# A change to a kernel

A Trainium2 kernel in raw Bass. Each change is traced through the code before it is run; then its result is given, and at the end why.

## The inputs

From the reference program:

~~~python
kernel_name = 'mk_dlrm_tower_d1_rec_r8_a3cba7'
~~~

The reference program's inputs, by name, type and shape:

~~~text
dense_ctx: float32 [2048, 16]
ids: int32 [2048, 32]
tbl_0: float32 [1000, 64]
tbl_1: float32 [12500, 64]
tbl_2: float32 [125000, 64]
tbl_3: float32 [1250, 64]
tbl_4: float32 [12500, 64]
tbl_5: float32 [1250, 64]
tbl_6: float32 [1250, 64]
tbl_7: float32 [1000, 64]
tbl_8: float32 [1000, 64]
tbl_9: float32 [1250, 64]
tbl_10: float32 [12500, 64]
tbl_11: float32 [1250, 64]
tbl_12: float32 [125000, 64]
tbl_13: float32 [1000, 64]
tbl_14: float32 [125000, 64]
tbl_15: float32 [1000, 64]
tbl_16: float32 [1250, 64]
tbl_17: float32 [1250, 64]
tbl_18: float32 [1000, 64]
tbl_19: float32 [1000, 64]
tbl_20: float32 [1000, 64]
tbl_21: float32 [1250, 64]
tbl_22: float32 [1250, 64]
tbl_23: float32 [12500, 64]
tbl_24: float32 [1000, 64]
tbl_25: float32 [1250, 64]
tbl_26: float32 [1000, 64]
tbl_27: float32 [1000, 64]
tbl_28: float32 [12500, 64]
tbl_29: float32 [12500, 64]
tbl_30: float32 [1000, 64]
tbl_31: float32 [1250, 64]
W_top1: float32 [512, 512]
b_top1: float32 [512]
W_top2: float32 [512, 256]
b_top2: float32 [256]
W_top3: float32 [256, 1]
~~~

## The kernel

This version passes the check below.

~~~python
from contextlib import ExitStack
import concourse.bass as bass
import numpy as np
from concourse import mybir
P = 128
BATCH, FIELDS, DIM = 2048, 32, 64
VOCAB = [1000, 12500, 125000, 1250, 12500, 1250, 1250, 1000, 1000, 1250, 12500, 1250, 125000, 1000, 125000, 1000,
         1250, 1250, 1000, 1000, 1000, 1250, 1250, 12500, 1000, 1250, 1000, 1000, 12500, 12500, 1000, 1250]
GATHERED = [f for v in (125000, 12500) for f in range(FIELDS) if VOCAB[f] == v]
SMALL = [f for v in (1250, 1000) for f in range(FIELDS) if VOCAB[f] == v]
NG = len(GATHERED)
SCANNED = GATHERED[-1]
SCAN_ROWS = VOCAB[SCANNED] // 125
FIRST_SCANNED = 2
DENSE = 16
PAIRS = [(i, j) for i in range(FIELDS - 1) for j in range(i + 1, FIELDS)]
H1, H2 = 512, 256
CHUNKS = BATCH // P
TILE_CHUNKS = 2
TB = TILE_CHUNKS * P
TILES = BATCH // TB
TURNS = TILES // 2
PACKS, STRIPS = 6, 4
SLOTS = PACKS * STRIPS
STRIP = P // STRIPS
BLOCKS = 125
ROWS = [10, 10, 8, 8]
RMAX = max(ROWS)
PARTS = 3
TABLE = []
for vocab in (1250, 1000):
    own = [f for f in SMALL if VOCAB[f] == vocab]
    TABLE += own + [None] * (SLOTS // 2 - len(own))
PAIRS_OF_PACKS = PACKS // 2
NUMBERS = SLOTS * BATCH // P
HALF = SLOTS // 2 * TB
PLACE = {f: n for n, f in enumerate(GATHERED + SMALL)}
SUMROWS = PARTS * FIELDS
KT = H1 // P
NT2 = H2 // P
PAIR_ROWS_LAST = len(PAIRS) - (KT - 1) * P
GATHERS = NG * TILE_CHUNKS
GROUPS = 3
PER_GROUP = GATHERS // GROUPS
LATER_GATHERS = GATHERS - TILE_CHUNKS
LATER_LAST = PER_GROUP - TILE_CHUNKS
BROADCASTS = STRIPS + STRIPS
SCAN_CHUNKS = 4
SCAN_PIECES = [(0, 112), (112, 13)]
ROUND = 12582912.0
BF16_ONE = np.uint16(0x3F80)
def constants():
    sum_rows = np.zeros((P, PACKS, SUMROWS))
    row_in_block = np.full(P, -1.0)
    for g in range(STRIPS):
        for part in range(PARTS):
            for r in range(ROWS[g]):
                p = g * STRIP + part * RMAX + r
                row_in_block[p] = r
                for q in range(PACKS):
                    if TABLE[g * PACKS + q] is not None:
                        sum_rows[p, q, part * FIELDS + PLACE[TABLE[g * PACKS + q]]] = 1
    pair = np.zeros((P, KT, 2, P))
    for n, ij in enumerate(PAIRS):
        for side in range(2):
            for part in range(PARTS):
                pair[part * FIELDS + PLACE[ij[side]], n // P, side, n % P] = 1
    scan = np.zeros((P, PARTS, SUMROWS))
    for part in range(PARTS):
        scan[:SCAN_ROWS, part, part * FIELDS + PLACE[SCANNED]] = 1
    ones = np.concatenate([scan.reshape(P, -1), sum_rows.reshape(P, -1), pair.reshape(P, -1), np.eye(P)], axis=1)
    rows = np.repeat([ROWS[0], ROWS[-1]], P // 2)
    counters = np.stack([np.arange(P), row_in_block, 1.0 / rows, -rows], axis=1).astype(np.float32)
    return ones.astype(np.uint16) * BF16_ONE, counters
def dlrm_tower(nc, ids_rows, ids_slots, ids_scan, dense_t, small_tables, tables, W1, b1, W2, b2, W3, ones, counters, out):
    fp32, bf16, i32 = mybir.dt.float32, mybir.dt.bfloat16, mybir.dt.int32
    small = mybir.dt.uint8
    ALU, ACT, AX = mybir.AluOpType, mybir.ActivationFunctionType, mybir.AxisListType
    ctx = ExitStack()
    with ctx:
        def sb(name, shape, dt):
            return ctx.enter_context(nc.sbuf_tensor(name, shape, dt))
        def pb(name):
            return ctx.enter_context(nc.psum_tensor(name, [P, 512], fp32))
        def sem(name):
            return ctx.enter_context(nc.semaphore(name))
        ones_sb = sb("ones_sb", list(ones.shape), bf16)
        ends = np.cumsum([PARTS * SUMROWS, PACKS * SUMROWS, KT * 2 * P, P]).tolist()
        sel_scan = ones_sb[0:SCAN_ROWS, 0:ends[0]].rearrange("p (k m) -> p k m", k=PARTS)
        sel_rows = ones_sb[:, ends[0]:ends[1]].rearrange("p (q m) -> p q m", q=PACKS)
        sel_pair = ones_sb[0:SUMROWS, ends[1]:ends[2]].rearrange("p (k s m) -> p k s m", k=KT, s=2)
        ident = ones_sb[:, ends[2]:ends[3]]
        count_sb = sb("count_sb", [P, 4], fp32)
        block_of_p, row_of_p, inverse_of_p, minus_rows_of_p = [count_sb[:, n:n + 1] for n in range(4)]
        W1_sb = sb("W1_sb", [P, KT, H1], fp32)
        W2_sb = sb("W2_sb", [P, KT, H2], fp32)
        W3_sb = sb("W3_sb", [P, NT2], fp32)
        b1_sb = sb("b1_sb", [P, KT], fp32)
        b2_sb = sb("b2_sb", [P, NT2], fp32)
        rows = sb("rows", [P, PACKS, sum(ROWS) * DIM], fp32)
        sums = sb("sums", [P, SLOTS, RMAX], fp32)
        rest = sb("rest", [P, 2, SLOTS, RMAX], fp32)
        sum_parts = sb("sum_parts", [P, SLOTS, STRIP], bf16)
        number = sb("number", [P, NUMBERS], i32)
        scaled = sb("scaled", [P, NUMBERS], fp32)
        block = sb("block", [P, NUMBERS], fp32)
        block_small = sb("block_small", [P, NUMBERS], small)
        row_small = sb("row_small", [P, NUMBERS], small)
        scan_rows = rows[:, 0:3, :].rearrange("p q n -> p (q n)")[:, 0:SCAN_ROWS * DIM]
        scan_sums = sb("scan_sums", [P, SCAN_ROWS], fp32)
        scan_rest = sb("scan_rest", [P, 2, SCAN_ROWS], fp32)
        scan_parts = sb("scan_parts", [P, PARTS, SCAN_ROWS], bf16)
        scan_number = sb("scan_number", [P, CHUNKS], i32)
        scan_scaled = sb("scan_scaled", [P, CHUNKS], fp32)
        scan_block = sb("scan_block", [P, CHUNKS], fp32)
        scan_small = sb("scan_small", [P, 2, CHUNKS], small)
        scan_dram = nc.dram_tensor("scan_dram", [2, BATCH], small).ap()
        scan_all = sb("scan_all", [P, 2, BATCH], small)
        scan_onehot = sb("scan_onehot", [P, 2, TB], bf16)
        scan_picked = sb("scan_picked", [P, 2, PARTS, TB], bf16)
        blocks_dram = nc.dram_tensor("blocks_dram", [2, TILES, HALF], small).ap()
        row_dram = nc.dram_tensor("row_dram", [2, TILES, HALF], small).ap()
        index = sb("index", [P, CHUNKS, FIELDS], i32)
        block_all = sb("block_all", [P, 2, SLOTS * TB], small)
        row_all = sb("row_all", [P, 2, PACKS, TB], small)
        onehot = sb("onehot", [P, 2, SLOTS, TB], bf16)
        picked = sb("picked", [P, 2, PACKS, TB], bf16)
        gathered = sb("gathered", [P, 2, GATHERS, DIM], fp32)
        gsum = sb("gsum", [P, 2, NG, TILE_CHUNKS], fp32)
        grest = sb("grest", [P, 2, 2, NG, TILE_CHUNKS], fp32)
        gparts = sb("gparts", [P, 2, TILE_CHUNKS, PARTS, FIELDS], bf16)
        sums_t = sb("sums_t", [SUMROWS, 2, TB], bf16)
        right = sb("right", [P, 2, 2, TB], fp32)
        z = sb("z", [P, 2, KT, TB], fp32)
        h1 = sb("h1", [P, KT, TB], fp32)
        h2 = sb("h2", [P, NT2, TB], fp32)
        y_all = sb("y_all", [P, CHUNKS], fp32)
        ps_look = [pb("ps_look0"), pb("ps_look1")]
        ps_s = pb("ps_s")
        ps_left, ps_right = pb("ps_left"), pb("ps_right")
        ps_h1 = [pb("ps_h1a"), pb("ps_h1b")]
        ps_h2 = pb("ps_h2")
        ps_sum = ps_s[0:SUMROWS, 0:TB]
        ps_second = [ps_h2[:, 0:TB], ps_h1[0][:, 0:TB]]
        ps_y = ps_h1[1][:, 0:TILE_CHUNKS]
        ids_in = sem("ids_in")
        const_in = sem("const_in")
        count_in = sem("count_in")
        first_weights_in = sem("first_weights_in")
        weights_in = sem("weights_in")
        bias_in = sem("bias_in")
        table_in = [sem(f"table_in{s}") for s in range(SLOTS)]
        blocks_found = sem("blocks_found")
        blocks_stored = sem("blocks_stored")
        broadcast_in = [sem(f"broadcast_in{b}") for b in range(2)]
        index_in = sem("index_in")
        dense_in = [sem(f"dense_in{b}") for b in range(2)]
        gather_in = [[sem(f"gather_in{b}{g}") for g in range(GROUPS)] for b in range(2)]
        dve_step = sem("dve_step")
        tables_split = sem("tables_split")
        onehot_built = sem("onehot_built")
        looked_up = sem("looked_up")
        row_picked = sem("row_picked")
        gather_summed = sem("gather_summed")
        scan_table_in = [sem(f"scan_table_in{k}") for k in range(SCAN_CHUNKS)]
        scan_numbers_in = sem("scan_numbers_in")
        scan_split = sem("scan_split")
        scan_onehot_built = sem("scan_onehot_built")
        scan_looked_up = sem("scan_looked_up")
        scan_row_picked = sem("scan_row_picked")
        gather_split = sem("gather_split")
        sums_in_psum = sem("sums_in_psum")
        sums_copied = sem("sums_copied")
        pairs_in_psum = sem("pairs_in_psum")
        right_copied = sem("right_copied")
        z_ready = sem("z_ready")
        h1_in_psum = sem("h1_in_psum")
        h1_ready = sem("h1_ready")
        h2_in_psum = sem("h2_in_psum")
        h2_ready = sem("h2_ready")
        y_in_psum = sem("y_in_psum")
        y_free = sem("y_free")
        out_written = sem("out_written")
        def slots_of(q):
            return [s for s in range(q, SLOTS, PACKS) if TABLE[s] is not None]
        def columns(s):
            g = s // PACKS
            return slice(sum(ROWS[:g]) * DIM, sum(ROWS[:g + 1]) * DIM)
        def load_pack(eng, q):
            for s in slots_of(q):
                eng.dma_start(rows[:, q, columns(s)], small_tables[q, :, columns(s)]).then_inc(table_in[s], 16)
        bl = ctx.enter_context(nc.Block())
        @bl.sync
        def _(sp):
            W = PACKS * TB
            def load_tile(t, b):
                for g in range(STRIPS):
                    sp.dma_start(block_all[:, b, g * W:(g + 1) * W],
                                 blocks_dram[g // 2, bass.ds(t, 1), g % 2 * W:(g % 2 + 1) * W].broadcast_to([P, W])
                                 ).then_inc(broadcast_in[b], 16)
            def load_rows(t, b):
                for g in range(STRIPS):
                    sp.dma_start(row_all[g * STRIP:(g + 1) * STRIP, b, :, :].rearrange("p q n -> p (q n)"),
                                 row_dram[g // 2, bass.ds(t, 1), g % 2 * W:(g % 2 + 1) * W].broadcast_to([STRIP, W])
                                 ).then_inc(broadcast_in[b], 16)
            def load_dense(t, b):
                sp.dma_start(z[PAIR_ROWS_LAST:P, b, KT - 1, :], dense_t[bass.ds(t, 1), :, :].rearrange("o d n -> (o d) n")
                             ).then_inc(dense_in[b], 16)
            sp.dma_start(number[:, :], ids_slots).then_inc(ids_in, 16)
            sp.dma_start(scan_number[:, :], ids_scan).then_inc(ids_in, 16)
            sp.dma_start(count_sb[:, :], counters).then_inc(count_in, 16)
            sp.dma_start(index[:, :, :], ids_rows).then_inc(index_in, 16)
            load_pack(sp, 0)
            sp.wait_ge(blocks_found, 4)
            sp.dma_start(blocks_dram.rearrange("h t n -> (h t n)").rearrange("(p x) -> p x", p=P), block_small[:, :]
                         ).then_inc(blocks_stored, 16)
            sp.dma_start(row_dram.rearrange("h t n -> (h t n)").rearrange("(p x) -> p x", p=P), row_small[:, :]
                         ).then_inc(blocks_stored, 16)
            sp.dma_start(scan_dram.rearrange("s (p x) -> p s x", p=P),
                         scan_small[:, :, :]).then_inc(blocks_stored, 16)
            load_pack(sp, 1)
            sp.wait_ge(blocks_stored, 48)
            load_tile(0, 0)
            load_rows(0, 0)
            for q in range(2, PACKS):
                load_pack(sp, q)
            sp.dma_start(ones_sb[:, :], ones.bitcast(bf16)).then_inc(const_in, 16)
            load_dense(0, 0)
            for k in range(KT):
                sp.dma_start(W1_sb[:, k, :], W1[k * P:(k + 1) * P, :]).then_inc(first_weights_in, 16)
            load_tile(1, 1)
            load_rows(1, 1)
            sp.dma_start(scan_all[:, :, :], scan_dram.rearrange("(o s) n -> o s n", o=1).broadcast_to([P, 2, BATCH])
                         ).then_inc(scan_numbers_in, 16)
            load_dense(1, 1)
            sp.dma_start(b1_sb[:, :], b1).then_inc(bias_in, 16)
            sp.dma_start(b2_sb[:, :], b2).then_inc(bias_in, 16)
            sp.dma_start(W3_sb[:, :], W3).then_inc(weights_in, 16)
            sp.dma_start(W2_sb[:, :, :], W2.rearrange("(k p) n -> p k n", p=P)).then_inc(weights_in, 16)
            with sp.Fori(0, TURNS - 1) as turn:
                for b in range(2):
                    t = turn * 2 + b
                    sp.wait_ge(onehot_built, t + 1)
                    load_tile(t + 2, b)
                    sp.wait_ge(row_picked, t * PAIRS_OF_PACKS + PAIRS_OF_PACKS)
                    load_rows(t + 2, b)
                    sp.wait_ge(h1_in_psum, t * 2 + 2)
                    load_dense(t + 2, b)
            sp.wait_ge(y_free, TILES + 1)
            sp.dma_start(out, y_all[:, :]).then_inc(out_written, 16)
            sp.wait_ge(out_written, 16)
        @bl.gpsimd
        def _(pool):
            pool.wait_ge(index_in, 16)
            for t in range(TILES):
                b = t % 2
                for n in range(GATHERS if t < FIRST_SCANNED else LATER_GATHERS):
                    f, c = divmod(n, TILE_CHUNKS)
                    if t >= 2 and n % PER_GROUP == 0:
                        pool.wait_ge(gather_summed, (t - 2) * GROUPS + n // PER_GROUP + 1)
                    pool.indirect_dma_start(
                        gathered[:, b, n, :], None, tables[GATHERED[f]],
                        bass.IndirectOffsetOnAxis(index[:, t * TILE_CHUNKS + c, GATHERED[f]:GATHERED[f] + 1], 0)
                    ).then_inc(gather_in[b][n // PER_GROUP], 16)
        @bl.scalar
        def _(act):
            act.nop().then_inc(y_free, 1)
            def copy_sums(t, b):
                act.wait_ge(sums_in_psum, t + 1)
                act.activation(sums_t[:, b, :], ps_sum, ACT.Copy).then_inc(sums_copied, 1)
            def copy_right(t, half, ps):
                act.wait_ge(pairs_in_psum, t * 2 + half + 1)
                act.activation(right[:, half, :, :].rearrange("p k n -> p (k n)"), ps[:, :], ACT.Copy
                               ).then_inc(right_copied, 1)
            def second_units(t, k):
                act.wait_ge(h2_in_psum, t * NT2 + k + 1)
                act.activation(h2[:, k, :], ps_second[k], ACT.Relu, bias=b2_sb[:, k:k + 1]).then_inc(h2_ready, 1)
            def prepare_apart(t, b):
                copy_sums(t, b)
                copy_right(t, 0, ps_right)
                copy_right(t, 1, ps_h1[1])
            def tile(t, b, prepare):
                for k in range(KT):
                    if k % 2 == 0:
                        act.wait_ge(h1_in_psum, t * 2 + k // 2 + 1)
                    act.activation(h1[:, k, :], ps_h1[k // 2][:, k % 2 * TB:(k % 2 + 1) * TB], ACT.Relu,
                                   bias=b1_sb[:, k:k + 1]).then_inc(h1_ready, 1)
                    if prepare and k == 1:
                        copy_sums(t + 1, 1 - b)
                for k in range(NT2):
                    if prepare:
                        copy_right(t + 1, k, ps_right)
                    second_units(t, k)
                act.wait_ge(y_in_psum, t + 1)
                act.activation(y_all[:, bass.ds(t * TILE_CHUNKS, TILE_CHUNKS)], ps_y, ACT.Copy
                               ).then_inc(y_free, 1)
            prepare_apart(0, 0)
            w = SCAN_ROWS // SCAN_CHUNKS * DIM
            act.wait_ge(tables_split, 2)
            for k in range(SCAN_CHUNKS):
                for first, n in SCAN_PIECES:
                    act.dma_start(scan_rows[first:first + n, k * w:(k + 1) * w],
                                  tables[SCANNED].rearrange("(p r) d -> p (r d)", r=SCAN_ROWS)[
                                      first:first + n, k * w:(k + 1) * w]).then_inc(scan_table_in[k], 16)
            act.wait_ge(bias_in, 32)
            with act.Fori(0, TURNS - 1) as turn:
                for b in range(2):
                    tile(turn * 2 + b, b, True)
            tile(TILES - 2, 0, True)
            tile(TILES - 1, 1, False)
        @bl.vector
        def _(dve):
            steps = [0]
            SPLIT_STEPS = 4
            def step(instruction, base=0):
                steps[0] += 1
                instruction.then_inc(dve_step, 1)
                dve.wait_ge(dve_step, base + steps[0])
            def split(parts, value, left, base=0):
                step(dve.tensor_copy(parts[0], value), base)
                step(dve.tensor_tensor(left[0], value, parts[0], ALU.subtract), base)
                step(dve.tensor_copy(parts[1], left[0]), base)
                step(dve.tensor_tensor(left[1], left[0], parts[1], ALU.subtract), base)
                return dve.tensor_copy(parts[2], left[1])
            def build_onehot(t, b, arrivals, scan):
                dve.wait_ge(broadcast_in[b], arrivals)
                dve.tensor_scalar(onehot[:, b, :, :].rearrange("p s n -> p (s n)"), block_all[:, b, :],
                                  block_of_p, None, ALU.is_equal).then_inc(onehot_built, 1)
                if scan:
                    dve.wait_ge(scan_numbers_in, 16)
                    dve.tensor_scalar(scan_onehot[:, b, :], scan_all[:, 0, bass.ds(t * TB, TB)], block_of_p, None, ALU.is_equal
                                      ).then_inc(scan_onehot_built, 1)
            def pick_rows(t, b, i):
                dve.wait_ge(looked_up, t * PAIRS_OF_PACKS + i + 1)
                dve.scalar_tensor_tensor(
                    picked[:, b, 2 * i:2 * i + 2, :].rearrange("p q n -> p (q n)"),
                    row_all[:, b, 2 * i:2 * i + 2, :].rearrange("p q n -> p (q n)"),
                    row_of_p, ps_look[i % 2][:, :], ALU.is_equal, ALU.mult).then_inc(row_picked, 1)
            def pick_scan_rows(t, b):
                for i, parts in enumerate((slice(0, 2), slice(2, 3))):
                    dve.wait_ge(scan_looked_up, (t - FIRST_SCANNED) * 2 + i + 1)
                    k = parts.stop - parts.start
                    dve.scalar_tensor_tensor(
                        scan_picked[0:SCAN_ROWS, b, parts, :],
                        scan_all[0:SCAN_ROWS, 1:2, bass.ds(t * TB, TB)].broadcast_to([SCAN_ROWS, k, TB]), block_of_p[0:SCAN_ROWS, :],
                        ps_look[1 - i][0:SCAN_ROWS, 0:k * TB].rearrange("p (k n) -> p k n", k=k),
                        ALU.is_equal, ALU.mult).then_inc(scan_row_picked, 1)
            def sum_gathered(t, b, arrivals, last_gathers, base):
                for g in range(GROUPS):
                    dve.wait_ge(gather_in[b][g], arrivals[g])
                    first = g * PER_GROUP
                    n = slice(first, first + (PER_GROUP if g < GROUPS - 1 else last_gathers))
                    dve.tensor_reduce(gsum[:, b, :, :].rearrange("p f c -> p (f c)")[:, n],
                                      gathered[:, b, n, :], AX.X, ALU.add).then_inc(gather_summed, 1)
                dve.wait_ge(gather_summed, t * GROUPS + GROUPS)
                split([gparts[:, b, :, k, 0:NG].rearrange("p c f -> p f c") for k in range(PARTS)],
                      gsum[:, b, :, :], [grest[:, b, k, :, :] for k in range(2)], base).then_inc(gather_split, 1)
            def multiply_pairs(t, b, half, ps=ps_left):
                dve.wait_ge(right_copied, t * 2 + half + 1)
                if half == 0:
                    dve.tensor_tensor(z[:, b, 0:2, :].rearrange("p k n -> p (k n)"), ps[:, :],
                                      right[:, 0, :, :].rearrange("p k n -> p (k n)"), ALU.mult).then_inc(z_ready, 1)
                else:
                    dve.tensor_tensor(z[:, b, 2, :], ps[:, 0:TB], right[:, 1, 0, :], ALU.mult
                                      ).then_inc(z_ready, 1)
                    dve.tensor_tensor(z[0:PAIR_ROWS_LAST, b, 3, :], ps[0:PAIR_ROWS_LAST, TB:2 * TB],
                                      right[0:PAIR_ROWS_LAST, 1, 1, :], ALU.mult).then_inc(z_ready, 1)
            dve.wait_ge(ids_in, 32)
            dve.wait_ge(count_in, 16)
            step(dve.tensor_scalar(scaled[:, :], number[:, :], inverse_of_p, -0.45, ALU.mult, ALU.add))
            step(dve.tensor_scalar(block[:, :], scaled[:, :], ROUND, -ROUND, ALU.add, ALU.add))
            dve.tensor_copy(block_small[:, :], block[:, :]).then_inc(blocks_found, 1)
            dve.scalar_tensor_tensor(row_small[:, :], block[:, :], minus_rows_of_p, number[:, :], ALU.mult, ALU.add
                                     ).then_inc(blocks_found, 1)
            step(dve.tensor_scalar(scan_scaled[:, :], scan_number[:, :], 1.0 / SCAN_ROWS, -0.495, ALU.mult, ALU.add))
            step(dve.tensor_scalar(scan_block[:, :], scan_scaled[:, :], ROUND, -ROUND, ALU.add, ALU.add))
            dve.tensor_copy(scan_small[:, 0, :], scan_block[:, :]).then_inc(blocks_found, 1)
            dve.scalar_tensor_tensor(scan_small[:, 1, :], scan_block[:, :], -float(SCAN_ROWS), scan_number[:, :],
                                     ALU.mult, ALU.add).then_inc(blocks_found, 1)
            for b in range(2):
                dve.memset(scan_picked[:, b, :, :], 0.0).then_inc(scan_row_picked, 1)
            dve.memset(sum_parts[:, :, :], 0.0).then_inc(dve_step, 1)
            dve.memset(gparts[:, :, :, :, :], 0.0).then_inc(dve_step, 1)
            dve.memset(sums[:, :, :], 0.0).then_inc(dve_step, 1)
            steps[0] += 3
            dve.wait_ge(dve_step, steps[0])
            for i in range(PAIRS_OF_PACKS):
                for q in (2 * i, 2 * i + 1):
                    for s in slots_of(q):
                        dve.wait_ge(table_in[s], 16)
                        dve.tensor_reduce(sums[:, s, 0:ROWS[s // PACKS]],
                                          rows[:, q, columns(s)].rearrange("p (r d) -> p r d", d=DIM),
                                          AX.X, ALU.add).then_inc(dve_step, 1)
                        steps[0] += 1
                dve.wait_ge(dve_step, steps[0])
                def of_pair(x):
                    return x.rearrange("p (g q) r -> p g q r", g=STRIPS)[:, :, 2 * i:2 * i + 2, :]
                split([of_pair(sum_parts[:, :, k * RMAX:(k + 1) * RMAX]) for k in range(PARTS)],
                      of_pair(sums[:, :, :]), [of_pair(rest[:, k, :, :]) for k in range(2)]).then_inc(tables_split, 1)
                if i == 0:
                    build_onehot(0, 0, 16 * BROADCASTS, False)
                if i == 1:
                    pick_rows(0, 0, 0)
                    pick_rows(0, 0, 1)
            arrivals = [16 * PER_GROUP] * GROUPS
            sum_gathered(0, 0, arrivals, PER_GROUP, 0)
            pick_rows(0, 0, 2)
            build_onehot(1, 1, 16 * BROADCASTS, False)
            multiply_pairs(0, 0, 0)
            multiply_pairs(0, 0, 1, ps_h1[0])
            for i in range(PAIRS_OF_PACKS):
                pick_rows(1, 1, i)
            sum_gathered(1, 1, arrivals, PER_GROUP, 0)
            for b in range(2):
                step(dve.memset(gsum[:, b, NG - 1, :], 0.0))
            def sum_scanned(k):
                w = SCAN_ROWS // SCAN_CHUNKS
                dve.wait_ge(scan_table_in[k], 16 * len(SCAN_PIECES))
                step(dve.tensor_reduce(scan_sums[0:BLOCKS, k * w:(k + 1) * w],
                                       scan_rows[0:BLOCKS, k * w * DIM:(k + 1) * w * DIM].rearrange(
                                           "p (r d) -> p r d", d=DIM), AX.X, ALU.add))
                if k == SCAN_CHUNKS - 1:
                    split([scan_parts[0:BLOCKS, k, :] for k in range(PARTS)], scan_sums[0:BLOCKS, :],
                          [scan_rest[0:BLOCKS, k, :] for k in range(2)]).then_inc(scan_split, 1)
            def tile(t, b, turn, base, scan_now=False):
                build_onehot(t + 2, b, (turn + 2) * 16 * BROADCASTS, True)
                if scan_now:
                    sum_scanned(0)
                pick_rows(t + 2, b, 0)
                pick_rows(t + 2, b, 1)
                multiply_pairs(t + 1, 1 - b, 0)
                if scan_now:
                    sum_scanned(1)
                pick_rows(t + 2, b, 2)
                multiply_pairs(t + 1, 1 - b, 1)
                if scan_now:
                    sum_scanned(2)
                    sum_scanned(3)
                later = [(turn + 2) * 16 * PER_GROUP] * (GROUPS - 1)
                sum_gathered(t + 2, b, later + [(turn + 1) * 16 * LATER_LAST + 16 * PER_GROUP], LATER_LAST, base)
            tile(0, 0, 0, 0, scan_now=True)
            pick_scan_rows(2, 0)
            tile(1, 1, 0, 0)
            before = steps[0]
            with dve.Fori(1, TURNS - 1) as turn:
                for b in range(2):
                    t = turn * 2 + b
                    steps[0] = before
                    pick_scan_rows(t + 1, 1 - b)
                    tile(t, b, turn, (t - 2) * SPLIT_STEPS)
            pick_scan_rows(TILES - 1, 1)
            multiply_pairs(TILES - 1, 1, 0)
            multiply_pairs(TILES - 1, 1, 1)
        @bl.tensor
        def _(pe):
            def look_up(t, b, i):
                for q in (2 * i, 2 * i + 1):
                    for g in range(STRIPS):
                        s = g * PACKS + q
                        last = pe.matmul(ps_look[i % 2][g * STRIP:(g + 1) * STRIP, q % 2 * TB:(q % 2 + 1) * TB],
                                         sum_parts[:, s, :], onehot[:, b, s, :], start=True, stop=True,
                                         tile_position=(0, g * STRIP))
                last.then_inc(looked_up, 1)
            def look_up_scanned(t, b, i):
                pe.wait_ge(scan_split, 1)
                pe.wait_ge(scan_onehot_built, t - FIRST_SCANNED + 1)
                pe.wait_ge(row_picked, t * PAIRS_OF_PACKS + i + 2)
                for part in ((0, 1), (2,))[i]:
                    last = pe.matmul(ps_look[1 - i][0:SCAN_ROWS, part % 2 * TB:(part % 2 + 1) * TB],
                                     scan_parts[0:BLOCKS, part, :], scan_onehot[0:BLOCKS, b, :],
                                     start=True, stop=True)
                last.then_inc(scan_looked_up, 1)
            def transposed_sums(t, b, scanned):
                pe.wait_ge(row_picked, t * PAIRS_OF_PACKS + PAIRS_OF_PACKS)
                for q in range(PACKS):
                    pe.matmul(ps_sum, sel_rows[:, q, :], picked[:, b, q, :], start=(q == 0), stop=False)
                if scanned:
                    pe.wait_ge(scan_row_picked, t * 2)
                    for part in range(PARTS):
                        pe.matmul(ps_sum, sel_scan[:, part, :], scan_picked[0:SCAN_ROWS, b, part, :],
                                  start=False, stop=False)
                pe.wait_ge(gather_split, t + 1)
                for c in range(TILE_CHUNKS):
                    last = pe.matmul(ps_sum[:, c * P:(c + 1) * P],
                                     gparts[:, b, c, :, :].rearrange("p k f -> p (k f)"), ident,
                                     start=False, stop=(c == TILE_CHUNKS - 1))
                last.then_inc(sums_in_psum, 1)
            def pair_factors(t, b, half, banks=(ps_left, ps_right)):
                for k in range(2):
                    for side, ps in enumerate(banks):
                        last = pe.matmul(ps[:, k * TB:(k + 1) * TB], sel_pair[:, 2 * half + k, side, :],
                                         sums_t[:, b, :], start=True, stop=True)
                last.then_inc(pairs_in_psum, 1)
            def prepare_apart(t, b):
                transposed_sums(t, b, False)
                pe.wait_ge(sums_copied, t + 1)
                pair_factors(t, b, 0)
                pair_factors(t, b, 1, ps_h1)
            def tile(t, b, prepare, look, first=False, scanned=True):
                pe.wait_ge(dense_in[b], (t + 2 - b) * 8)
                pe.wait_ge(z_ready, t * 3 + 3)
                for n in range(KT):
                    if n == 1 and scanned:
                        for i in range(2):
                            look_up_scanned(t + 1, 1 - b, i)
                    if n == 1 and first:
                        pe.wait_ge(row_picked, PAIRS_OF_PACKS + 1)
                        look_up(1, 1, PAIRS_OF_PACKS - 1)
                    if n == 2:
                        if prepare:
                            transposed_sums(t + 1, 1 - b, True)
                        pe.wait_ge(y_free, t + 1)
                    for k in range(KT):
                        last = pe.matmul(ps_h1[n // 2][:, n % 2 * TB:(n % 2 + 1) * TB],
                                         W1_sb[:, k, n * P:(n + 1) * P], z[:, b, k, :],
                                         start=(k == 0), stop=(k == KT - 1))
                    if n % 2:
                        last.then_inc(h1_in_psum, 1)
                if look:
                    pe.wait_ge(onehot_built, t + 3)
                    look_up(t + 2, b, 0)
                    look_up(t + 2, b, 1)
                for n in range(NT2):
                    if prepare:
                        if n == 0:
                            pe.wait_ge(sums_copied, t + 2)
                        else:
                            pe.wait_ge(z_ready, t * 3 + 4)
                        pair_factors(t + 1, 1 - b, n)
                    if n == 0:
                        pe.wait_ge(weights_in, 32)
                    for k in range(KT):
                        if n == 0:
                            pe.wait_ge(h1_ready, t * KT + k + 1)
                        last = pe.matmul(ps_second[n], W2_sb[:, k, n * P:(n + 1) * P], h1[:, k, :],
                                         start=(k == 0), stop=(k == KT - 1))
                    last.then_inc(h2_in_psum, 1)
                    if look and n == 0:
                        pe.wait_ge(row_picked, (t + 2) * PAIRS_OF_PACKS + 1)
                        look_up(t + 2, b, 2)
                pe.wait_ge(h2_ready, t * NT2 + NT2)
                for c in range(TILE_CHUNKS):
                    for k in range(NT2):
                        last = pe.matmul(ps_y[:, c:c + 1], h2[:, k, c * P:(c + 1) * P], W3_sb[:, k:k + 1],
                                         start=(k == 0), stop=(k == NT2 - 1))
                last.then_inc(y_in_psum, 1)
            pe.wait_ge(onehot_built, 1)
            for i in range(PAIRS_OF_PACKS):
                pe.wait_ge(tables_split, i + 1)
                if i == PAIRS_OF_PACKS - 1:
                    pe.wait_ge(row_picked, 1)
                look_up(0, 0, i)
            pe.wait_ge(const_in, 16)
            prepare_apart(0, 0)
            pe.wait_ge(onehot_built, 2)
            look_up(1, 1, 0)
            look_up(1, 1, 1)
            pe.wait_ge(first_weights_in, 16 * KT)
            tile(0, 0, True, True, first=True, scanned=False)
            tile(1, 1, True, True)
            with pe.Fori(1, TURNS - 1) as turn:
                for b in range(2):
                    tile(turn * 2 + b, b, True, True)
            tile(TILES - 2, 0, True, False)
            tile(TILES - 1, 1, False, False, scanned=False)
def kernel(**inputs):
    import concourse.bacc as _bacc
    from concourse.bass_utils import run_bass_kernel_spmd as _run
    nc = _bacc.Bacc("TRN2", target_bir_lowering=False, num_devices=1)
    a = {k: np.ascontiguousarray(v) for k, v in inputs.items()}
    ids = a["ids"].reshape(P, CHUNKS, FIELDS)
    by_slot = ids[:, :, [SMALL[0] if f is None else f for f in TABLE]]
    by_slot = by_slot.reshape(P, TILES, TILE_CHUNKS, 2, SLOTS // 2).transpose(3, 1, 4, 2, 0)
    ones, counters = constants()
    packed = np.zeros((PACKS, P, sum(ROWS) * DIM), np.float32)
    for s, f in enumerate(TABLE):
        g, q = divmod(s, PACKS)
        if f is not None:
            packed[q, :BLOCKS, sum(ROWS[:g]) * DIM:sum(ROWS[:g + 1]) * DIM] = a[f"tbl_{f}"].reshape(BLOCKS, -1)
    arrays = {
        "ids_rows": ids,
        "small_tables": packed,
        "ids_slots": by_slot.reshape(P, NUMBERS),
        "ids_scan": ids[:, :, SCANNED].T.reshape(P, CHUNKS),
        "dense_t": a["dense_ctx"].reshape(P, TILES, TILE_CHUNKS, DENSE).transpose(1, 3, 2, 0).reshape(TILES, DENSE, TB),
        "W1": a["W_top1"], "b1": a["b_top1"].reshape(KT, P).T,
        "W2": a["W_top2"], "b2": a["b_top2"].reshape(NT2, P).T,
        "W3": a["W_top3"].reshape(NT2, P).T, "ones": ones, "counters": counters,
    }
    for f in GATHERED:
        arrays[f"tbl_{f}"] = a[f"tbl_{f}"]
    arrays = {k: np.ascontiguousarray(v) for k, v in arrays.items()}
    ap = {k: nc.dram_tensor(f"in_{k}", v.shape, mybir.dt.from_np(v.dtype), kind="ExternalInput").ap()
          for k, v in arrays.items()}
    out = nc.dram_tensor("out_y", (P, CHUNKS), mybir.dt.float32, kind="ExternalOutput").ap()
    dlrm_tower(nc, ap["ids_rows"], ap["ids_slots"], ap["ids_scan"], ap["dense_t"], ap["small_tables"],
               {f: ap[f"tbl_{f}"] for f in GATHERED},
               ap["W1"], ap["b1"], ap["W2"], ap["b2"], ap["W3"], ap["ones"], ap["counters"], out)
    r = _run(nc, [{f"in_{k}": v for k, v in arrays.items()}], core_ids=[0])
    return r.results[0]["out_y"].reshape(BATCH, 1)
~~~

## The check

Each version is built for the chip and then run in the instruction-level simulator with its race detector on. The run must end, and the outputs must be finite and agree with the reference within bounds. A version can fail by a data race, a semaphore race, a deadlock, NaN or inf, wrong values, a read of memory that it has not written, or a refusal by the build. The simulator fills memory that was never written with NaN and refuses most reads of bytes that still belong to an earlier tile.

## Change 1, to the kernel above

~~~diff
--- before.py
+++ after.py
@@ -47,6 +47,7 @@
 BROADCASTS = STRIPS + STRIPS
 SCAN_CHUNKS = 4
 SCAN_PIECES = [(0, 112), (112, 13)]
+WARM_UP = 10
 ROUND = 12582912.0
 BF16_ONE = np.uint16(0x3F80)
 def constants():
@@ -134,7 +135,7 @@
         z = sb("z", [P, 2, KT, TB], fp32)
         h1 = sb("h1", [P, KT, TB], fp32)
         h2 = sb("h2", [P, NT2, TB], fp32)
-        y_all = sb("y_all", [P, CHUNKS], fp32)
+        y_all = sb("y_all", [1, BATCH], fp32)
         ps_look = [pb("ps_look0"), pb("ps_look1")]
         ps_s = pb("ps_s")
         ps_left, ps_right = pb("ps_left"), pb("ps_right")
@@ -142,7 +143,7 @@
         ps_h2 = pb("ps_h2")
         ps_sum = ps_s[0:SUMROWS, 0:TB]
         ps_second = [ps_h2[:, 0:TB], ps_h1[0][:, 0:TB]]
-        ps_y = ps_h1[1][:, 0:TILE_CHUNKS]
+        ps_y = ps_h1[1][0:1, 0:TB]
         ids_in = sem("ids_in")
         const_in = sem("const_in")
         count_in = sem("count_in")
@@ -179,7 +180,7 @@
         h2_in_psum = sem("h2_in_psum")
         h2_ready = sem("h2_ready")
         y_in_psum = sem("y_in_psum")
-        y_free = sem("y_free")
+        y_copied = sem("y_copied")
         out_written = sem("out_written")
         def slots_of(q):
             return [s for s in range(q, SLOTS, PACKS) if TABLE[s] is not None]
@@ -246,7 +247,7 @@
                     load_rows(t + 2, b)
                     sp.wait_ge(h1_in_psum, t * 2 + 2)
                     load_dense(t + 2, b)
-            sp.wait_ge(y_free, TILES + 1)
+            sp.wait_ge(y_copied, TILES)
             sp.dma_start(out, y_all[:, :]).then_inc(out_written, 16)
             sp.wait_ge(out_written, 16)
         @bl.gpsimd
@@ -264,7 +265,6 @@
                     ).then_inc(gather_in[b][n // PER_GROUP], 16)
         @bl.scalar
         def _(act):
-            act.nop().then_inc(y_free, 1)
             def copy_sums(t, b):
                 act.wait_ge(sums_in_psum, t + 1)
                 act.activation(sums_t[:, b, :], ps_sum, ACT.Copy).then_inc(sums_copied, 1)
@@ -279,7 +279,12 @@
                 copy_sums(t, b)
                 copy_right(t, 0, ps_right)
                 copy_right(t, 1, ps_h1[1])
-            def tile(t, b, prepare):
+            def copy_results(t):
+                act.wait_ge(y_in_psum, t + 1)
+                act.activation(y_all[:, bass.ds(t * TB, TB)], ps_y, ACT.Copy).then_inc(y_copied, 1)
+            def tile(t, b, prepare, first=False):
+                if not first:
+                    copy_results(t - 1)
                 for k in range(KT):
                     if k % 2 == 0:
                         act.wait_ge(h1_in_psum, t * 2 + k // 2 + 1)
@@ -291,9 +296,6 @@
                     if prepare:
                         copy_right(t + 1, k, ps_right)
                     second_units(t, k)
-                act.wait_ge(y_in_psum, t + 1)
-                act.activation(y_all[:, bass.ds(t * TILE_CHUNKS, TILE_CHUNKS)], ps_y, ACT.Copy
-                               ).then_inc(y_free, 1)
             prepare_apart(0, 0)
             w = SCAN_ROWS // SCAN_CHUNKS * DIM
             act.wait_ge(tables_split, 2)
@@ -303,11 +305,14 @@
                                   tables[SCANNED].rearrange("(p r) d -> p (r d)", r=SCAN_ROWS)[
                                       first:first + n, k * w:(k + 1) * w]).then_inc(scan_table_in[k], 16)
             act.wait_ge(bias_in, 32)
-            with act.Fori(0, TURNS - 1) as turn:
+            tile(0, 0, True, first=True)
+            tile(1, 1, True)
+            with act.Fori(1, TURNS - 1) as turn:
                 for b in range(2):
                     tile(turn * 2 + b, b, True)
             tile(TILES - 2, 0, True)
             tile(TILES - 1, 1, False)
+            copy_results(TILES - 1)
         @bl.vector
         def _(dve):
             steps = [0]
@@ -496,10 +501,17 @@
                 pe.wait_ge(sums_copied, t + 1)
                 pair_factors(t, b, 0)
                 pair_factors(t, b, 1, ps_h1)
+            def third_layer(t):
+                pe.wait_ge(h2_ready, t * NT2 + NT2)
+                for k in range(NT2):
+                    last = pe.matmul(ps_y, W3_sb[:, k:k + 1], h2[:, k, :], start=(k == 0), stop=(k == NT2 - 1))
+                last.then_inc(y_in_psum, 1)
             def tile(t, b, prepare, look, first=False, scanned=True):
                 pe.wait_ge(dense_in[b], (t + 2 - b) * 8)
                 pe.wait_ge(z_ready, t * 3 + 3)
                 for n in range(KT):
+                    if n == 1 and not first:
+                        third_layer(t - 1)
                     if n == 1 and scanned:
                         for i in range(2):
                             look_up_scanned(t + 1, 1 - b, i)
@@ -509,7 +521,8 @@
                     if n == 2:
                         if prepare:
                             transposed_sums(t + 1, 1 - b, True)
-                        pe.wait_ge(y_free, t + 1)
+                        if not first:
+                            pe.wait_ge(y_copied, t)
                     for k in range(KT):
                         last = pe.matmul(ps_h1[n // 2][:, n % 2 * TB:(n % 2 + 1) * TB],
                                          W1_sb[:, k, n * P:(n + 1) * P], z[:, b, k, :],
@@ -538,19 +551,16 @@
                     if look and n == 0:
                         pe.wait_ge(row_picked, (t + 2) * PAIRS_OF_PACKS + 1)
                         look_up(t + 2, b, 2)
-                pe.wait_ge(h2_ready, t * NT2 + NT2)
-                for c in range(TILE_CHUNKS):
-                    for k in range(NT2):
-                        last = pe.matmul(ps_y[:, c:c + 1], h2[:, k, c * P:(c + 1) * P], W3_sb[:, k:k + 1],
-                                         start=(k == 0), stop=(k == NT2 - 1))
-                last.then_inc(y_in_psum, 1)
             pe.wait_ge(onehot_built, 1)
             for i in range(PAIRS_OF_PACKS):
+                if i == PAIRS_OF_PACKS - 1:
+                    pe.wait_ge(const_in, 16)
+                    for k in range(WARM_UP):
+                        pe.matmul(ps_h2[:, :], ident, ones_sb[:, 0:512], start=True, stop=True)
                 pe.wait_ge(tables_split, i + 1)
                 if i == PAIRS_OF_PACKS - 1:
                     pe.wait_ge(row_picked, 1)
                 look_up(0, 0, i)
-            pe.wait_ge(const_in, 16)
             prepare_apart(0, 0)
             pe.wait_ge(onehot_built, 2)
             look_up(1, 1, 0)
@@ -563,6 +573,7 @@
                     tile(turn * 2 + b, b, True, True)
             tile(TILES - 2, 0, True, False)
             tile(TILES - 1, 1, False, False, scanned=False)
+            third_layer(TILES - 1)
 def kernel(**inputs):
     import concourse.bacc as _bacc
     from concourse.bass_utils import run_bass_kernel_spmd as _run
@@ -592,9 +603,9 @@
     arrays = {k: np.ascontiguousarray(v) for k, v in arrays.items()}
     ap = {k: nc.dram_tensor(f"in_{k}", v.shape, mybir.dt.from_np(v.dtype), kind="ExternalInput").ap()
           for k, v in arrays.items()}
-    out = nc.dram_tensor("out_y", (P, CHUNKS), mybir.dt.float32, kind="ExternalOutput").ap()
+    out = nc.dram_tensor("out_y", (1, BATCH), mybir.dt.float32, kind="ExternalOutput").ap()
     dlrm_tower(nc, ap["ids_rows"], ap["ids_slots"], ap["ids_scan"], ap["dense_t"], ap["small_tables"],
                {f: ap[f"tbl_{f}"] for f in GATHERED},
                ap["W1"], ap["b1"], ap["W2"], ap["b2"], ap["W3"], ap["ones"], ap["counters"], out)
     r = _run(nc, [{f"in_{k}": v for k, v in arrays.items()}], core_ids=[0])
-    return r.results[0]["out_y"].reshape(BATCH, 1)
+    return r.results[0]["out_y"].reshape(CHUNKS, P).T.reshape(BATCH, 1)
~~~

### Trace

1. The diff, in order.
- `WARM_UP = 10` is added.
- `y_all` goes from [128, 16] to [1, 2048] fp32. `ps_y` becomes `ps_h1[1][0:1, 0:TB]`, one partition by 256 columns.
- `y_free` is dropped for `y_copied`, without the initial `nop`. SP waits for `y_copied` at `TILES`.
- ACT: `copy_results(t - 1)` runs at the head of tile t. Tiles 0 and 1 are peeled, `Fori` starts at 1, and a final `copy_results(7)` is added.
- PE: `third_layer(t - 1)` runs inside tile t at n == 1. The `y_free` wait becomes `y_copied >= t`. The tail of `tile`, with its `h2_ready` wait, is removed.
- PE: ten warm-up matmuls go into `ps_h2`, and the `const_in` wait moves earlier. `third_layer(7)` closes the stream.
- Output shape is (1, 2048), and the host reshape changes.

2. `y_all` and its layout. 2048 fp32 is 8192 bytes per partition against 64 before. `scan_all` takes 4096, `onehot` 24,576, `block_all` 12,288, `rows` 6*36*64*4 = 55,296, `gathered`: fields of vocab 125000 are 2, 12, 14 and of 12500 are 1, 4, 10, 23, 28, 29, so NG = 9, GATHERS = 18, 2*18*64*4 = 9216. Others: `W1_sb` 8192, `W2_sb` 4096, `z` 8192, `right` 4096, `h1` 4096, `h2` 2048, `picked` 6144, `row_all` 3072, `scan_picked` 3072, `index` 2048, `sums_t` 1024, `scan_onehot` 1024, `sum_parts` 1536. `ones_sb` has 288+576+1024+128 = 2016 columns, 4032 bytes. With a few KiB of small tensors the sum is about 175 KiB, below 208 KiB.

3. Third-layer operands. The stationary is `W3_sb[:, k:k + 1]`, 128 by 1; the moving is `h2[:, k, :]`, 128 by 256. The output is one partition by 256 fp32, 1 KiB of one bank. Both operands are fp32 and start at partition 0. The two k matmuls form one group with start then stop, and nothing opens another group in that bank between them. The contraction over units equals the earlier one transposed.

4. Host order. Column t*256 + c*128 + p is tile t, chunk c, row-in-chunk p. `reshape(CHUNKS, P).T` gives [p, chunk], the order of the old (P, CHUNKS) output. The values land in the old places.

5. Warm-up. `ident` is 128 by 128 bf16 and `ones_sb[:, 0:512]` lies within 2016 columns. Both come from the one `ones` DMA, and `const_in >= 16` precedes them. Could stale data in `ps_h2` matter? Its first use, `ps_second[0]`, starts with `start=True` on the same engine, and MATMULs complete in program order. SP issues the `ones` load after waits on `blocks_found` and `blocks_stored` only, so PE waiting there with `look_up(0, 0, 2)` pending blocks nobody that SP needs. This closes.

6. Deadlock around y. PE tile 1: `z_ready >= 6`, n = 0 matmuls, then `h2_ready >= 2`. ACT issues both h2 activations in its tile 0 before it meets `copy_results(0)`. `third_layer(0)` raises `y_in_psum` to 1; ACT copies and raises `y_copied` to 1; PE waits for `y_copied >= 1` before n = 2. ACT's wait for `h1_in_psum >= 3` follows, and PE supplies it after n = 1, with no need of `y_copied`. In a middle tile 4, values are `h2_ready` 8, `y_in_psum` 4, `y_copied` 4. At the last tile, `third_layer(7)` waits for 16 and ACT's last copy gives `y_copied` 8 = `TILES`. No cycle.

7. Bank `ps_h1[1]`. Is `ps_y` of tile t-1 written while ACT still reads that bank? `third_layer(t - 1)` waits for `h2_ready` at 2t. ACT activates h1 k = 2, 3 from that bank before its h2 activations, each of which also depends on PE work gated by `h1_ready`. The reads are over. Tile t's n = 2 write waits for `y_copied >= t`, so the y read is over as well.

8. Buffer `h2`. ACT rewrites it in tile t after `copy_results(t - 1)`, whose `y_in_psum >= t` comes after the third-layer reads. This is ordered.

9. Bank `ps_h1[0]`, which also holds `ps_second[1] = ps_h1[0][:, 0:TB]`. ACT reads it in `second_units(t - 1, 1)` and only then raises `h2_ready` to 2t. The old tail `pe.wait_ge(h2_ready, t * NT2 + NT2)` stood at the end of each tile, ahead of the next tile's first matmul. Now the wait sits in `third_layer`, called at n == 1. The n = 0 matmuls of tile t write `ps_h1[0][:, 0:TB]` first. Does another wait order them after ACT's read?

10. Trace for t = 1. PE ends tile 0 with the n = 1 second-layer matmuls into `ps_h1[0][:, 0:256]`, `h2_in_psum` = 2. It then waits for `dense_in[1] >= 16` and `z_ready >= 6`. `z_ready` 6 comes from DVE `multiply_pairs(1, 1, 1)`, which waits for `right_copied >= 4`. ACT raises that in `copy_right(1, 1, ps_right)`, and its program order is `copy_right(t + 1, k, ps_right)` then `second_units(t, k)`. So `right_copied` 4 precedes `second_units(0, 1)` and says nothing of it. `dense_in[1]` comes from an early SP load. PE may therefore start n = 0 of tile 1 while ACT reads, or has not yet read, the same 256 columns.

11. Could this be closed for a later t? For t = 4, the waits are `dense_in[0] >= 48` and `z_ready >= 15`; the former depends on `h1_in_psum >= 6` of tile 2, the latter on `right_copied` 10, which again precedes `second_units(3, 1)`. For t = 7 it is the same with `z_ready >= 24`. Nothing on PE observes `h2_ready` 2t before the overwrite. The Trainium skill (PSUM page) states that a TensorE write and a ScalarE read of one bank and quadrant at once collide. The overlap covers the same bytes, so it is also a write-after-read hazard.

12. Remaining place: `first=True` tile 0 skips y; `ps_h1[0]` there was read by DVE in `multiply_pairs(0, 0, 1, ps_h1[0])`, covered by `z_ready >= 3`.

13. Weighing. Shapes, values, warm-up and the y handshake all hold. The one fault is the removed end-of-tile `h2_ready` wait, which leaves PE's n = 0 write to `ps_h1[0][:, 0:TB]` unordered with ACT's read of `ps_second[1]` in every tile from 1 on. The race detector is expected to report it, first at tile 1, before any wrong output is compared.

Verdict before the run: it fails with a data race (chance of passing: 4 in 100).

### Result

The version failed with a data race.

~~~text
PsumBankConflict: PSUM bank conflict (core 0): PE WRITE(ps_h1a) and the earlier Activation READ(ps_h1a) both use PSUM bank 5, partitions 0-31, and nothing orders them: the earlier instruction is Activation instruction #20 and engine PE is only synchronized with Activation instructions through #19.
Prior Instruction I-644 : ACT Activation wait:S[h2_in_psum]>=2 out=[dt.float32@h2_set+256:[[512, 128], [1, 256]]] in=[dt.float32@ps_h1a_set:[[512, 128], [1, 256]], dt.float32@b2_sb_set+1:[[2, 128], [1, 1]], 1, 0] func=ActivationFunctionType.Relu  update:S[h2_ready]++1
Current Instruction I-1379 :  PE Matmult wait:S[z_ready]>=6 out=[dt.float32@ps_h1a_set:[[512, 128], [1, 256]]] in=[dt.float32@z_set+1024:[[2048, 128], [1, 256]], dt.float32@W1_sb_set:[[2048, 128], [1, 128]]] start_tensor_calc=True stop_tensor_calc=False tile_size=(128, 128) tile_position=(0, 0) 
~~~

## Trying a fix

Steps 9 and 10 found this: I-644 is `second_units(0, 1)`, Activation #20, and I-1379 is tile 1's first matmul. Its `z_ready` >= 6 reaches only #19, `copy_right(1, 1, ps_right)`. A repair must keep `ps_h1[0]` for a read that precedes `copy_right`.

~~~diff
--- before.py
+++ after.py
@@ -143,5 +143,5 @@
         ps_h2 = pb("ps_h2")
         ps_sum = ps_s[0:SUMROWS, 0:TB]
-        ps_second = [ps_h2[:, 0:TB], ps_h1[0][:, 0:TB]]
+        ps_second = [ps_h1[0][:, 0:TB], ps_h2[:, 0:TB]]
         ps_y = ps_h1[1][0:1, 0:TB]
         ids_in = sem("ids_in")
@@ -545,5 +545,5 @@
                     for k in range(KT):
                         if n == 0:
-                            pe.wait_ge(h1_ready, t * KT + k + 1)
+                            pe.wait_ge(h1_ready, t * KT + max(k + 1, 2))
                         last = pe.matmul(ps_second[n], W2_sb[:, k, n * P:(n + 1) * P], h1[:, k, :],
                                          start=(k == 0), stop=(k == KT - 1))
~~~

ACT now reads `ps_h1[0]` in `second_units(t - 1, 0)`, before `copy_right(t, 1, ps_right)`, which `z_ready` >= 3t + 3 covers. The next `ps_h2` write follows `third_layer(t - 1)` and its `h2_ready` wait. The new risk is writing `ps_h1[0]` while ACT reads its h1 half k = 1; `max(k + 1, 2)` closes that, also in tile 7, where no `sums_copied` wait helps. No cycle or extra space arises; an unseen second fault remains possible. Chance of passing: 90 in 100.

The patched version passed the check.

The run confirms that the swap and the added `h1_ready` order pass together; neither was run alone, and the patched version was not run on a chip. It cures the fault. The added order binds only in tile 7, where the k = 0 matmul gives up starting before ACT's h1 k = 1. "A repair must keep `ps_h1[0]` for a read that precedes `copy_right`" is too strong: `h2_ready` >= 2t before n = 0 also serves.

## Why change 1 failed

The deciding rule is the Trainium skill's (PSUM page): a TensorE write and a ScalarE read of one bank and quadrant at once collide. In the passing kernel, `pe.wait_ge(h2_ready, t * NT2 + NT2)` at the tail of each tile protected the bank. A chip could be harmed too, by wrong reads and error 1004, or by overwritten sums if PE comes first. Not run there.

The trace in hindsight. The forecast before the run of change 1 was right. Steps 9 and 10 decided it, and both hold. The recount in step 11 for tile 4 also holds: `dense_in[0] >= 48`, `z_ready >= 15`, `right_copied` 10.

The failure settles the pair at tile 1; tiles 2 to 7 follow from the code. The patched version, which differs only in the order of `ps_second` and in one `h1_ready` count, supports the closures on space, the one-row output and its host order, the warm-up and the `y_copied` handshake. The trace named no second fault, and the run showed none.

To carry over. When a change moves a block containing a semaphore wait later in an engine's stream, list each PSUM bank and each SBUF buffer that the wait also protected, aliases such as `ps_second` included. Then check that every access now issued ahead of it has another wait that covers the last access it conflicts with.
